# A change to a kernel

A Trainium2 kernel in Tile for eight cores. Each change is traced through the code before it is run; then its result is given, and at the end why.

## The inputs

From the reference program:

~~~python
kernel_name = 'mk_adaln_d1_jaxref_r4_eddf33'
~~~

The reference program's inputs, by name, type and shape, before any split over the cores:

~~~text
L0_attn_x: bfloat16 [16, 1024, 256]
L0_attn_q_w: bfloat16 [256, 256]
L0_attn_q_b: bfloat16 [256]
L0_attn_k_w: bfloat16 [256, 256]
L0_attn_k_b: bfloat16 [256]
L0_attn_v_w: bfloat16 [256, 256]
L0_attn_v_b: bfloat16 [256]
L0_attn_o_w: bfloat16 [256, 256]
L0_attn_o_b: bfloat16 [256]
L0_ffn_w_gate: bfloat16 [704, 256]
L0_ffn_w_up: bfloat16 [704, 256]
L0_ffn_w_down: bfloat16 [256, 704]
L0_c: bfloat16 [16, 256]
L0_wmod: bfloat16 [256, 1536]
~~~

## The kernel

This version passes the check below.

~~~python
import numpy as np
import concourse.bass as bass
import concourse.tile as tile
from concourse import mybir
from contextlib import ExitStack
F32 = mybir.dt.float32
BF = mybir.dt.bfloat16
F16 = mybir.dt.float16
I32 = mybir.dt.int32
I16 = mybir.dt.int16
ACT = mybir.ActivationFunctionType
OP = mybir.AluOpType
X = mybir.AxisListType.X
D, H, HD, S, I = 256, 16, 16, 1024, 704
CR = 63
def input_shard_spec():
    ax = ("core_a", "core_b", "hbm")
    return {
        "L0_attn_x": (ax, None, None),
        "L0_c": (ax, None),
        "L0_ffn_w_gate": (ax, None),
        "L0_ffn_w_up": (ax, None),
        "L0_ffn_w_down": (ax, None),
    }
def _consts(nc):
    slopes = np.array([(2.0 ** -0.5) * (2.0 ** -0.5) ** i for i in range(H)], np.float32)
    pos = np.arange(S, dtype=np.float32)
    ali = slopes[:, None] * pos[None, :]
    hi = ali.astype(np.float16)
    lo = (ali - hi.astype(np.float32)).astype(np.float16)
    kaug = np.zeros((2, 2, 16, 8, 512), np.float16)
    qaug = np.zeros((2, 16, 8, 512), np.float16)
    for h in range(H):
        for c in range(2):
            kaug[c, h % 2, 0, h // 2] = hi[h, 512 * c:512 * c + 512]
            kaug[c, h % 2, 1, h // 2] = lo[h, 512 * c:512 * c + 512]
            kaug[c, h % 2, 15, h // 2] = 1.0
        qaug[h % 2, 0, h // 2] = 1.0
        qaug[h % 2, 1, h // 2] = 1.0
    p = np.arange(64)[:, None]
    f = np.arange(128)[None, :]
    B = -60000.0
    msk = np.stack([np.where(f > p, B, 0.0), np.where(f > p + 64, B, 0.0),
                    np.where(p > f, B, 0.0), np.where(p + 64 > f, B, 0.0)], 1)
    msk = np.concatenate([msk, msk], 0).astype(np.float16)
    i64 = np.concatenate([np.eye(64), np.eye(64)], 0).astype(np.float16)
    c = {}
    c["kaug"] = nc.inline_tensor(kaug, name="c_kaug")
    c["qaug"] = nc.inline_tensor(qaug, name="c_qaug")
    c["msk"] = nc.inline_tensor(msk, name="c_msk")
    c["i64"] = nc.inline_tensor(i64, name="c_i64")
    c["id32"] = nc.inline_tensor(np.eye(128, dtype=np.float32), name="c_id32")
    c["id16"] = nc.inline_tensor(np.eye(128, dtype=np.float16), name="c_id16")
    c["nid16"] = nc.inline_tensor((-np.eye(128)).astype(np.float16), name="c_nid16")
    return c
class _Plan:
    def __init__(self):
        self.t = {"PE": 0.0, "ACT": 0.0, "DVE": 0.0, "POOL": 0.0}
        self.ready = {}
        self.last = {}
        self.cur = "main"
    def add(self, eng, cost, lat):
        same = self.last.get(self.cur) == eng and eng != "POOL"
        t0 = self.t[eng] if same else max(self.t[eng], self.ready.get(self.cur, 0.0))
        self.last[self.cur] = eng
        self.t[eng] = t0 + cost
        self.ready[self.cur] = t0 + cost + lat
def _n(ap):
    n = 1
    for d in ap.shape[1:]:
        n *= d
    return n
class _Eng:
    def __init__(self, eng, plan, key):
        self._e, self._p, self._k = eng, plan, key
    def __getattr__(self, name):
        f = getattr(self._e, name)
        if name in ("dma_start", "remote_dma_broadcast_einops"):
            return f
        p, k = self._p, self._k
        def call(*a, **kw):
            out = a[0]
            n = _n(out)
            if k == "PE":
                n = _n(kw["rhs"]) if "rhs" in kw else _n(out)
                half = kw.get("tile_position") is not None
                p.add(k, max(0.025, n * 0.0006) * (0.5 if half else 1.0), 0.15)
            elif k == "ACT":
                p.add(k, n * 0.000833 + 0.08, 0.15)
            elif k == "DVE":
                if name == "tensor_reduce":
                    c = _n(a[1]) * 0.00104 + 0.065
                elif name == "reciprocal":
                    c = n * 0.0083 + 0.06
                elif n < 100:
                    c = 0.07
                elif name == "tensor_scalar":
                    c = n * 0.0004 + 0.07
                elif out.dtype == F16:
                    c = n * 0.0007 + 0.06
                else:
                    c = n * 0.00104 + 0.07
                p.add(k, c, 0.08)
            else:
                c = n * 0.0011 + 0.25 if name == "tensor_scalar" else n * 0.0021 + 0.1
                p.add(k, c, 0.15)
            return f(*a, **kw)
        return call
def kernel(tc, ins, outs):
    nc = tc.nc
    plan = _Plan()
    V, G, A, PE = (_Eng(e, plan, k) for e, k in ((nc.vector, "DVE"), (nc.gpsimd, "POOL"), (nc.scalar, "ACT"), (nc.tensor, "PE")))
    SP = nc.sync
    consts = _consts(nc)
    x_in, c_in = ins["L0_attn_x"], ins["L0_c"]
    out = outs[0]
    with ExitStack() as es:
        cp = es.enter_context(tc.sbuf_pool(name="const", bufs=1))
        bp = es.enter_context(tc.sbuf_pool(name="batch", bufs=2))
        wp = es.enter_context(tc.sbuf_pool(name="work", bufs=2))
        pp = es.enter_context(tc.sbuf_pool(name="pexp", bufs=6))
        stp = es.enter_context(tc.psum_pool(name="st", bufs=3))
        op = es.enter_context(tc.psum_pool(name="acc", bufs=1))
        xp = es.enter_context(tc.psum_pool(name="mxp", bufs=2))
        mp = es.enter_context(tc.psum_pool(name="misc", bufs=2))
        def ps(shape, dt=F32):
            return mp.tile(shape, dt, name="mps", tag="mps")
        cs = cp.tile([2, D], BF, name="cs")
        SP.dma_start(cs[:], c_in[:, :])
        xs = []
        for b in range(2):
            xt = cp.tile([128, 8, D], BF, name=f"xt{b}")
            xs.append(xt)
        def load_x(b, q):
            SP.dma_start(xs[b][:, 4 * q:4 * q + 4, :], x_in[b, 512 * q:512 * q + 512, :].rearrange("(t p) f -> p t f", p=128))
        load_x(0, 0)
        wm = cp.tile([128, 2, 6 * D], BF, name="wm")
        A.dma_start(wm[:], ins["L0_wmod"].rearrange("(k p) f -> p k f", p=128))
        id32 = cp.tile([128, 128], F32, name="id32")
        id16 = cp.tile([128, 128], F16, name="id16")
        nid16 = cp.tile([128, 128], F16, name="nid16")
        msk = cp.tile([128, 4, 128], F16, name="msk")
        i64 = cp.tile([128, 64], F16, name="i64")
        A.dma_start(id32[:], consts["id32"][:, :])
        SP.dma_start(id16[:], consts["id16"][:, :])
        wns = {}
        for nm in ("k", "q", "v", "o"):
            wn = wp.tile([128, 2, D], BF, name="wn", bufs=2)
            (A if nm in "qk" else SP).dma_start(wn[:], ins[f"L0_attn_{nm}_w"].rearrange("(k p) f -> p k f", p=128))
            wns[nm] = wn
        bcol = cp.tile([128, 3, 2], BF, name="bcol")
        for i, nm in enumerate(("q", "k", "v")):
            SP.dma_start(bcol[:, i, :], ins[f"L0_attn_{nm}_b"].rearrange("(k p) -> p k", p=128))
        SP.dma_start(nid16[:], consts["nid16"][:, :])
        SP.dma_start(msk[:], consts["msk"][:, :, :])
        SP.dma_start(i64[:], consts["i64"][:, :])
        idb = cp.tile([128, 128], BF, name="idb")
        V.tensor_copy(idb[:], id16[:])
        zero = cp.tile([128, 136], F16, name="zero")
        V.memset(zero[:], 0.0)
        QA, KA, VA = {}, {}, {}
        def alloc_attn(b, c):
            qa = bp.tile([128, 8, 512], F16, name="QA", bufs=2)
            ka = bp.tile([128, 8, 512], F16, name="KA", bufs=3)
            va = bp.tile([128, 4, H, HD + 1], F16, name="VA", bufs=4)
            for j in range(2):
                SP.dma_start(qa[64 * j + 48:64 * j + 64, :, :], consts["qaug"][j, :, :, :])
                SP.dma_start(ka[64 * j + 48:64 * j + 64, :, :], consts["kaug"][c, j, :, :, :])
            G.memset(va[:, :, :, HD:HD + 1], 1.0)
            QA[b, c], KA[b, c], VA[b, c] = qa, ka, va
        ct = cp.tile([2, D], F32, name="ct")
        A.activation(ct[:], cs[:], ACT.Tanh, scale=0.5)
        V.scalar_tensor_tensor(ct[:], ct[:], 1.0, cs[:], op0=OP.add, op1=OP.mult)
        c2 = ct
        V.tensor_scalar(c2[:], ct[:], 128.0, None, op0=OP.mult)
        sT = cp.tile([128, 2, 2], F32, name="sT")
        p0 = ps([128, 2, 2])
        for k in range(2):
            PE.transpose(p0[:, k, :], c2[:, 128 * k:128 * k + 128], id32[0:2, 0:2])
        V.tensor_copy(sT[:], p0[:])
        sH = cp.tile([128, 2, 2], F16, name="sH")
        sL = cp.tile([128, 2, 2], F16, name="sL")
        V.tensor_copy(sH[:], sT[:])
        V.tensor_sub(sL[:], sT[:], sH[:])
        modT = cp.tile([128, 4, 2], F32, name="modT")
        for m in range(4):
            p0 = ps([128, 2])
            n = 0
            for k in range(2):
                for s_ in (sH, sL):
                    PE.matmul(p0[:], lhsT=wm[:, k, 128 * m:128 * m + 128], rhs=s_[:, k, :], start=n == 0, stop=n == 3)
                    n += 1
            V.tensor_scalar(modT[:, m, :], p0[:], 1.0 / 256, 1.0 if m >= 2 else 0.0, op0=OP.mult, op1=OP.add)
        ones = cp.tile([128, 128], F16, name="ones")
        V.memset(ones[:], 1.0)
        wT = {}
        def load_wT(nm):
            t = cp.tile([128, 2, D], BF, name=f"w{nm}T")
            p0 = ps([128, 2, D], BF)
            for k in range(2):
                for m in range(2):
                    PE.transpose(p0[:, k, 128 * m:128 * m + 128], wns[nm][:, m, 128 * k:128 * k + 128], idb[:])
            if nm == "q":
                A.activation(t[:], p0[:], ACT.Copy, scale=0.25)
            else:
                A.activation(t[:], p0[:], ACT.Copy)
            wT[nm] = t
        for nm in ("k", "q", "v"):
            load_wT(nm)
        bc32 = cp.tile([128, 3, 2], F32, name="bc32")
        V.tensor_copy(bc32[:], bcol[:])
        V.tensor_scalar(bc32[:, 0, :], bcol[:, 0, :], 0.25, None, op0=OP.mult)
        def ln_acc(mv, tiles, a, e):
            for i in range(a, e):
                st6 = wp.tile([128, 6], F32, name="st6", bufs=4)
                V.bn_stats(st6[:], tiles[i])
                V.bn_aggr(mv[:, i, :], st6[:])
        def ln_fin(mv, nt):
            v = wp.tile([128, 4], F32, name="lnv")
            y = wp.tile([128, 4], F32, name="lny")
            a = wp.tile([128, 4], F32, name="lna")
            nb = wp.tile([128, 4], F32, name="lnb")
            V.tensor_scalar(v[:, :nt], mv[:, :nt, 1], 1e-5, None, op0=OP.add)
            V.tensor_scalar(y[:, :nt].bitcast(I32), v[:, :nt].bitcast(I32), 1, None, op0=OP.logical_shift_right)
            V.tensor_scalar(y[:, :nt].bitcast(I32), y[:, :nt].bitcast(I32), -1.0, float(0x5F3759DF), op0=OP.mult, op1=OP.add)
            for _ in range(3):
                V.tensor_tensor(a[:, :nt], y[:, :nt], y[:, :nt], op=OP.mult)
                V.scalar_tensor_tensor(a[:, :nt], a[:, :nt], -0.5, v[:, :nt], op0=OP.mult, op1=OP.mult)
                V.scalar_tensor_tensor(y[:, :nt], a[:, :nt], 1.5, y[:, :nt], op0=OP.add, op1=OP.mult)
            V.scalar_tensor_tensor(nb[:, :nt], mv[:, :nt, 0], -1.0, y[:, :nt], op0=OP.mult, op1=OP.mult)
            return y, nb
        qk_ready = set()
        used = [0]
        pend1, pend2 = [], []
        freed = []
        def acq(k=0):
            while True:
                for t in [t for t in freed if t <= plan.t["PE"]]:
                    freed.remove(t)
                    used[0] -= 1
                if used[0] < (1 if pend1 else 2):
                    break
                yield
            used[0] += 1
        def rel(k=0):
            freed.append(plan.ready[plan.cur])
        def qkv(b, hf):
            sc = nc.dram_tensor(f"sc{b}{hf}", [2, 2, 256, 512], F16)
            tl = [xs[b][:, 4 * hf + t, :] for t in range(4)]
            mv = wp.tile([128, 4, 2], F32, name="mv", bufs=4)
            ln_acc(mv, tl, 0, 2)
            yield
            ln_acc(mv, tl, 2, 4)
            yield
            r, nb = ln_fin(mv, 4)
            hH = bp.tile([128, 2, 512], F16, name="hH")
            hL = bp.tile([128, 2, 512], F16, name="hL", bufs=1)
            nh = [wp.tile([128, 2, D], F32, name="hx", bufs=4) for _ in range(2)]
            for t in range(4):
                G.tensor_scalar(nh[t // 2][:, t % 2, :], tl[t], r[:, t:t + 1], nb[:, t:t + 1], op0=OP.mult, op1=OP.add)
            yield
            yield
            for k in range(2):
                yield from acq()
                p0 = ps([128, 512])
                for t in range(4):
                    PE.transpose(p0[:, 128 * t:128 * t + 128], nh[t // 2][:, t % 2, 128 * k:128 * k + 128], id32[:])
                yield
                h32 = wp.tile([128, 512], F32, name="h32")
                A.activation(hH[:, k, :], p0[:], ACT.Identity, bias=modT[:, k, b:b + 1], scale=modT[:, 2 + k, b:b + 1])
                A.activation(h32[:], p0[:], ACT.Identity, bias=modT[:, k, b:b + 1], scale=modT[:, 2 + k, b:b + 1])
                rel()
                (V if (b, hf) == (0, 0) else G).tensor_sub(hL[:, k, :], h32[:], hH[:, k, :])
                yield
            alloc_attn(b, hf)
            for nm, dst, i in (("k", KA[b, hf], 1), ("q", QA[b, hf], 0)):
                for m in range(2):
                    hi = wp.tile([128, 512], F16, name="hi", bufs=3)
                    lo = wp.tile([128, 512], F16, name="lo", bufs=3)
                    yield from acq()
                    p0 = ps([128, 512])
                    nn = 0
                    for s_ in (hH, hL):
                        for k in range(2):
                            PE.matmul(p0[:], lhsT=wT[nm][:, k, 128 * m:128 * m + 128], rhs=s_[:, k, :], start=nn == 0, stop=nn == 3)
                            nn += 1
                    yield
                    bias = bc32[:, i, m:m + 1]
                    A.activation(hi[:], p0[:], ACT.Identity, bias=bias)
                    if (b, hf) == (0, 0):
                        V.scalar_tensor_tensor(lo[:], p0[:], bias, hi[:], op0=OP.add, op1=OP.subtract)
                    else:
                        f32 = wp.tile([128, 512], F32, name="h32")
                        A.activation(f32[:], p0[:], ACT.Identity, bias=bias)
                        G.tensor_sub(lo[:], f32[:], hi[:])
                    rel()
                    SP.dma_start(sc[i, 0, 128 * m:128 * m + 128, :], hi[:])
                    SP.dma_start(sc[i, 1, 128 * m:128 * m + 128, :], lo[:])
                    yield
                for s_, w in enumerate((0, 1, 0) if nm == "k" else (0, 0, 1)):
                    for j in range(2):
                        (A if (b, hf) == (0, 0) and j else SP).dma_start(dst[64 * j + 16 * s_:64 * j + 16 * s_ + 16, :, :],
                                     sc[i, w, :, :].rearrange("(g j d) c -> j d g c", j=2, d=16)[j])
            for t2 in range(2):
                yield from acq()
                p0 = ps([128, 2, D])
                for t in range(2):
                    for k in range(2):
                        o = 128 * (2 * t2 + t)
                        PE.matmul(p0[:, t, :], lhsT=hH[:, k, o:o + 128], rhs=wT["v"][:, k, :], start=k == 0, stop=k == 1)
                yield
                A.activation(VA[b, hf][:, 2 * t2:2 * t2 + 2, :, 0:HD], p0[:].rearrange("p t (h d) -> p t h d", d=HD), ACT.Copy)
                rel()
                yield
            qk_ready.add((b, hf))
        def max_ops(b, c, g):
            qa = QA[b, c]
            W = c + 1
            mx = wp.tile([128, 2, 4, W], F32, name=f"mx{c}", bufs=4)
            out_ = []
            def op(t, cc, j):
                nk = 512 if cc < c else 128 * (t + 1)
                last = cc == c
                px = xp.tile([128, 512], F32, name="xps")
                o = 64 * j
                PE.matmul(px[:, :nk], lhsT=qa[o:o + CR, g, 128 * t:128 * t + 128], rhs=KA[b, cc][o:o + CR, g, 0:nk],
                          start=True, stop=not last, tile_position=(o, 0), skip_group_check=True)
                if last:
                    for u in range(2):
                        PE.matmul(px[:, nk - 128 + 64 * u:nk - 64 + 64 * u], lhsT=msk[o:o + 64, 2 + u, :], rhs=i64[o:o + 64, :],
                                  start=False, stop=u == 1, tile_position=(o, 0), skip_group_check=True)
                V.tensor_reduce(mx[:, j, t, cc:cc + 1], px[:, :nk], axis=X, op=OP.max)
            def fin0():
                m16 = wp.tile([128, 8], F16, name="m16", bufs=6)
                if W == 1:
                    V.tensor_copy(m16[:], mx[:].rearrange("p j t w -> p (j t w)"))
                else:
                    V.tensor_tensor(m16[:].rearrange("p (j t) -> p j t", j=2), mx[:, :, :, 0], mx[:, :, :, 1], op=OP.max)
                return m16
            def fin1(m16):
                pT = ps([8, 128])
                PE.matmul(pT[:], lhsT=m16[:], rhs=nid16[:], start=True, stop=True)
                return pT
            def fin2(pT):
                mT = wp.tile([8, 128], F16, name="mT")
                V.tensor_copy(mT[:], pT[:])
                for j in range(2):
                    SP.dma_start(qa[64 * j + CR:64 * j + CR + 1, g, :], mT[4 * j:4 * j + 4, :])
            return [(op, t, cc, j) for t in range(4) for cc in range(W) for j in range(2)], fin0, fin1, fin2
        Os, Ps, Abs = {}, {}, {}
        def qk_exp(b, c, g, kt):
            qa = QA[b, c]
            q0 = max(0, 128 * kt - 512 * c)
            n = 512 - q0
            ka = KA[b, kt // 4]
            kc = 128 * (kt % 4)
            sts = [stp.tile([128, 512], F32, name="sps") for j in range(2)]
            PE.matmul(sts[0][:], lhsT=id16[:], rhs=msk[:].rearrange("p a b -> p (a b)"), start=True, stop=True, skip_group_check=True)
            for j in range(2):
                o = 64 * j
                PE.matmul(sts[j][:, :n], lhsT=ka[o:o + 64, g, kc:kc + 128], rhs=qa[o:o + 64, g, q0:512],
                          start=True, stop=kt < 4 * c, tile_position=(o, 0), skip_group_check=True)
            if kt >= 4 * c:
                for u in range(2):
                    for j in range(2):
                        o = 64 * j
                        PE.matmul(sts[j][:, 64 * u:64 * u + 64], lhsT=msk[o:o + 64, u, :], rhs=i64[o:o + 64, :], start=False,
                                  stop=u == 1, tile_position=(o, 0), skip_group_check=True)
            pj = []
            for j in range(2):
                P = pp.tile([128, 512], BF, name="P")
                A.activation(P[:, :n], sts[j][:, :n], ACT.Exp)
                pj.append(P)
            Ps[b, c, g, kt] = pj
        def pv(b, c, g, kt):
            q0 = max(0, 128 * kt - 512 * c)
            if kt == 0:
                O = op.tile([128, 4, 2, HD + 1], F32, name="O")
                Os[b, c, g] = O
                PE.matmul(O[:].rearrange("p a b c -> p (a b c)"), lhsT=zero[:, 0:128], rhs=zero[:, 0:136], start=True, stop=False, skip_group_check=True)
            O = Os[b, c, g]
            pj = Ps.pop((b, c, g, kt))
            for j in range(2):
                for qt in range(q0 // 128, 4):
                    off = 128 * qt - q0
                    PE.matmul(O[:, qt, j, :], lhsT=pj[j][:, off:off + 128], rhs=VA[b, kt // 4][:, kt % 4, 2 * g + j, :],
                              start=False, stop=kt == 4 * c + qt, skip_group_check=True)
            if kt == 4 * c + 3:
                Ab = Abs[b, c]
                R = wp.tile([128, 4, 2], F32, name="R")
                V.reciprocal(R[:], O[:, :, :, HD])
                V.tensor_tensor(Ab[:, :, 32 * g:32 * g + 32].rearrange("p t (j d) -> p t j d", j=2), O[:, :, :, 0:HD],
                                R[:].unsqueeze(3).broadcast_to([128, 4, 2, HD]), op=OP.mult)
        C22 = float(2 ** 22)
        def quant32(src, dst, P, nb):
            mx = wp.tile([128, 32], F32, name="qmx", bufs=4)
            rs = wp.tile([128, 32], F32, name="qrs", bufs=4)
            V.tensor_reduce(mx[:P, :nb], src, axis=X, op=OP.max, apply_absolute_value=True)
            yield
            V.tensor_scalar(mx[:P, :nb], mx[:P, :nb], (1.0 + 2.0 ** -22) / 6.0, 1e-12, op0=OP.mult, op1=OP.max)
            yield
            V.reciprocal(rs[:P, :nb], mx[:P, :nb])
            y = wp.tile([128, 32, 16], F32, name="qy", bufs=4)
            m = wp.tile([128, 32, 16], F32, name="qm", bufs=4)
            q = y
            G.tensor_tensor(y[:P, :nb], src, rs[:P, :nb].unsqueeze(2).broadcast_to([P, nb, 16]), op=OP.mult)
            yield
            yield
            V.tensor_scalar(m[:P, :nb].bitcast(I32), y[:P, :nb].bitcast(I32), 0x7F800000, None, op0=OP.bitwise_and)
            yield
            V.tensor_scalar(m[:P, :nb], m[:P, :nb], 1.0, 1.5 * C22, op0=OP.max, op1=OP.mult)
            G.tensor_tensor(y[:P, :nb], y[:P, :nb], m[:P, :nb], op=OP.add)
            G.tensor_tensor(q[:P, :nb], y[:P, :nb], m[:P, :nb], op=OP.subtract)
            G.tensor_tensor(dst, q[:P, :nb], mx[:P, :nb].unsqueeze(2).broadcast_to([P, nb, 16]), op=OP.mult)
            yield
            yield
            yield
        def quant16(src, dst, nb):
            mx = wp.tile([128, 44], F32, name="hmx", bufs=4)
            rs = wp.tile([128, 44], F32, name="hrs", bufs=4)
            V.tensor_reduce(mx[:, :nb], src, axis=X, op=OP.max, apply_absolute_value=True)
            yield
            V.tensor_scalar(mx[:, :nb], mx[:, :nb], 1.0 / 6.0, 1e-12, op0=OP.mult, op1=OP.max)
            yield
            V.reciprocal(rs[:, :nb], mx[:, :nb])
            y = wp.tile([128, 44, 16], F16, name="hy", bufs=4)
            m = wp.tile([128, 44, 16], F16, name="hm", bufs=4)
            G.tensor_tensor(y[:, :nb], src, rs[:, :nb].unsqueeze(2).broadcast_to([128, nb, 16]), op=OP.mult)
            yield
            yield
            V.tensor_scalar(m[:, :nb].bitcast(I16), y[:, :nb].bitcast(I16), 0x7C00, None, op0=OP.bitwise_and)
            yield
            V.tensor_scalar(m[:, :nb], m[:, :nb], 1.0, 768.0, op0=OP.max, op1=OP.mult)
            yield
            V.tensor_tensor(y[:, :nb], y[:, :nb], m[:, :nb], op=OP.add)
            yield
            V.tensor_tensor(y[:, :nb], y[:, :nb], m[:, :nb], op=OP.subtract)
            G.tensor_tensor(dst, y[:, :nb], mx[:, :nb].unsqueeze(2).broadcast_to([128, nb, 16]), op=OP.mult)
            yield
            yield
        NW = 2 * 88 * 2 + 6 * 32
        wall = cp.tile([128, 8, NW], F16, name="wall")
        def ffn_weights():
            wmine = cp.tile([128, NW], F16, name="wmine")
            G.memset(wmine[:], 0.0)
            for i, nm in enumerate(("gate", "up")):
                wn = wp.tile([88, D], BF, name="fwn")
                SP.dma_start(wn[:], ins[f"L0_ffn_w_{nm}"][:, :])
                wq = wp.tile([88, D], F16, name="fwq")
                yield from quant32(wn[:].rearrange("p (a e) -> p a e", e=16), wq[:].rearrange("p (a e) -> p a e", e=16), 88, 16)
                yield from acq()
                p0 = ps([128, 2, 88], F16)
                for k in range(2):
                    PE.transpose(p0[:, k, :], wq[:, 128 * k:128 * k + 128], id16[:88, :88])
                yield
                V.tensor_copy(wmine[:, 176 * i:176 * i + 176], p0[:].rearrange("p k n -> p (k n)"))
                rel()
                yield
            wn = wp.tile([32, I], BF, name="fwn2", bufs=1)
            SP.dma_start(wn[:], ins["L0_ffn_w_down"][:, :])
            wq = wp.tile([32, I], F16, name="fwq2", bufs=1)
            for u in range(2):
                sl = slice(352 * u, 352 * u + 352)
                yield from quant32(wn[:, sl].rearrange("p (a e) -> p a e", e=16), wq[:, sl].rearrange("p (a e) -> p a e", e=16), 32, 22)
            yield from acq()
            p0 = ps([128, 6, 32], F16)
            for k in range(6):
                P = 128 if k < 5 else 64
                PE.transpose(p0[:P, k, :], wq[:, 128 * k:128 * k + P], id16[:32, :32])
            yield
            V.tensor_copy(wmine[:, 352:352 + 160], p0[:, 0:5, :].rearrange("p k n -> p (k n)"))
            V.tensor_copy(wmine[:64, 512:544], p0[:64, 5, :])
            rel()
            yield
            stack = ExitStack()
            cc = stack.enter_context(tc.collective(replica_groups=[list(range(8))], shared_outs=[wall[:]], sems=1))
            (recv,) = cc.sems
            yield
            cc.remote_dma_broadcast_einops(wall[:], wmine[:], remote_sem=recv, repeat="R p f -> S p R f")
            for _ in range(12):
                yield
            cc.wait_inc(recv, 16, acquire=[wall[:]])
            stack.close()
            wall_ok[0] = True
            yield
        wall_ok = [False]
        def w_gu(i, k, q):
            return wall[:, 2 * q:2 * q + 2, 176 * i + 88 * k:176 * i + 88 * k + 88]
        rowmod, woG, boG = {}, [], []
        def rowmods():
            sHB = wp.tile([128, 2, 2, 128], F16, name="xq", bufs=4)
            sLB = wp.tile([128, 2, 2, 128], F16, name="xq", bufs=4)
            sH32 = cp.tile([128, 2, 2], F32, name="sH32")
            sL32 = cp.tile([128, 2, 2], F32, name="sL32")
            G.tensor_copy(sH32[:], sH[:])
            G.tensor_copy(sL32[:], sL[:])
            for k in range(2):
                for b in range(2):
                    G.tensor_scalar(sHB[:, k, b, :], ones[:], sH32[:, k, b:b + 1], None, op0=OP.mult)
                    G.tensor_scalar(sLB[:, k, b, :], ones[:], sL32[:, k, b:b + 1], None, op0=OP.mult)
            for b in range(2):
                for sec, nm in ((2, "ga"), (3, "sb"), (4, "cb"), (5, "gb")):
                    yield from acq()
                    p0 = ps([128, D])
                    n = 0
                    for k in range(2):
                        for s_ in (sHB, sLB):
                            PE.matmul(p0[:], lhsT=s_[:, k, b, :], rhs=wm[:, k, D * sec:D * sec + D], start=n == 0, stop=n == 3)
                            n += 1
                    yield
                    t = cp.tile([128, D], F32, name=f"{nm}{b}")
                    if nm == "sb":
                        A.activation(t[:], p0[:], ACT.Copy, scale=1.0 / 256)
                    elif nm == "cb":
                        A.activation(t[:], p0[:], ACT.Copy, scale=1.0 / 256, bias=1.0)
                    else:
                        sg = wp.tile([128, D], F32, name="y0", bufs=3)
                        mg = wp.tile([128, D], F32, name="y0", bufs=3)
                        A.activation(t[:], p0[:], ACT.Copy, scale=1.0 / 256)
                        V.tensor_scalar(sg[:], t[:], 0.0, 2.0, op0=OP.is_ge, op1=OP.mult)
                        V.scalar_tensor_tensor(mg[:], t[:], -1.0, t[:], op0=OP.mult, op1=OP.max)
                        V.tensor_scalar(mg[:], mg[:], 0.25, None, op0=OP.max)
                        V.scalar_tensor_tensor(t[:], sg[:], -1.0, mg[:], op0=OP.add, op1=OP.mult)
                    rowmod[nm, b] = t
                    rel()
                    yield
            yield from acq()
            load_wT("o")
            rel()
            obr = cp.tile([1, D], BF, name="obr")
            SP.dma_start(obr[:], ins["L0_attn_o_b"][:].unsqueeze(0))
            one1 = cp.tile([1, 128], BF, name="one1")
            V.memset(one1[:], 1.0)
            bvB = cp.tile([128, 2, 128], BF, name="bvB")
            for k in range(2):
                G.tensor_scalar(bvB[:, k, :], ones[:], bc32[:, 2, k:k + 1], None, op0=OP.mult)
            yield from acq()
            pbo = ps([128, D])
            PE.matmul(pbo[:], lhsT=one1[:], rhs=obr[:], start=True, stop=False)
            for k in range(2):
                PE.matmul(pbo[:], lhsT=bvB[:, k, :], rhs=wT["o"][:, k, :], start=False, stop=k == 1)
            for b in range(2):
                t = wp.tile([128, D], F32, name="y0", bufs=3)
                V.tensor_tensor(t[:], pbo[:], rowmod["ga", b][:], op=OP.mult)
                bh = cp.tile([1, D], F16, name=f"boH{b}")
                bl = cp.tile([1, D], F16, name=f"boL{b}")
                V.tensor_copy(bh[:], t[0:1, :])
                V.tensor_sub(bl[:], t[0:1, :], bh[:])
                hl = cp.tile([2, D], F16, name=f"boG{b}")
                SP.dma_start(hl[0:1, :], bh[:])
                SP.dma_start(hl[1:2, :], bl[:])
                boG.append(hl)
            rel()
            yield
            for b in range(2):
                wo = cp.tile([128, 2, D], F16, name=f"woG{b}")
                for k in range(2):
                    G.tensor_tensor(wo[:, k, :], wT["o"][:, k, :], rowmod["ga", b][:], op=OP.mult)
                woG.append(wo)
                yield
        def bcn(t, n):
            return t[:].unsqueeze(1).broadcast_to([128, n, D])
        def ffn(b, c, t0, n, pa=None, bk=0):
            pa = pa or ps
            Ab = Abs[b, c]
            x1 = bp.tile([128, 2, D], F32, name="x1", bufs=4)
            yield from acq(bk)
            pT = pa([128, 2, 2, 128], F16)
            for t in range(n):
                for k in range(2):
                    PE.transpose(pT[:, t, k, :], Ab[:, t0 + t, 128 * k:128 * k + 128], id16[:])
            yield
            aT = bp.tile([128, 2, 2, 128], F16, name="aT", bufs=3)
            A.activation(aT[:, :n], pT[:, :n], ACT.Copy)
            rel(bk)
            yield
            yield from acq(bk)
            p0 = pa([128, 2, D])
            for t in range(n):
                PE.matmul(p0[:, t, :], lhsT=idb[:], rhs=xs[b][:, 4 * c + t0 + t, :], start=True, stop=False)
                PE.matmul(p0[:, t, :], lhsT=ones[0:2, :], rhs=boG[b][:], start=False, stop=False)
                for k in range(2):
                    PE.matmul(p0[:, t, :], lhsT=aT[:, t, k, :], rhs=woG[b][:, k, :], start=False, stop=k == 1)
            yield
            A.activation(x1[:, :n, :], p0[:, :n, :], ACT.Copy)
            rel(bk)
            yield
            mv = wp.tile([128, 4, 2], F32, name="mv", bufs=4)
            ln_acc(mv, [x1[:, t, :] for t in range(n)], 0, n)
            yield
            r, nb = ln_fin(mv, n)
            h2 = wp.tile([128, 2, D], F32, name="hx", bufs=4)
            for t in range(n):
                G.tensor_scalar(h2[:, t, :], x1[:, t, :], r[:, t:t + 1], nb[:, t:t + 1], op0=OP.mult, op1=OP.add)
            G.tensor_tensor(h2[:, :n], h2[:, :n], bcn(rowmod["cb", b], n), op=OP.mult)
            G.tensor_tensor(h2[:, :n], h2[:, :n], bcn(rowmod["sb", b], n), op=OP.add)
            yield
            yield
            yield
            xq = wp.tile([128, 2, D], F16, name="xq", bufs=4)
            yield from quant32(h2[:, :n].rearrange("p t (a e) -> p (t a) e", e=16), xq[:, :n].rearrange("p t (a e) -> p (t a) e", e=16), 128, 16 * n)
            yield from acq(bk)
            pT = pa([128, 2, 2, 128], F16)
            for t in range(n):
                for k in range(2):
                    PE.transpose(pT[:, t, k, :], xq[:, t, 128 * k:128 * k + 128], id16[:])
            yield
            xT = bp.tile([128, 2, 2, 128], F16, name="xT", bufs=4)
            A.activation(xT[:, :n], pT[:, :n], ACT.Copy)
            rel(bk)
            yield
            ym = bp.tile([128, 2, D], BF, name="ym", bufs=4)
            yms[b, c, t0] = ym
            hhs = {}
            def gu(t):
                while nhh[0] == 4:
                    yield
                nhh[0] += 1
                hh = wp.tile([128, I], F16, name="hh", bufs=4)
                hhs[t] = hh
                for q in range(4):
                    yield from acq(bk)
                    pg = pa([128, 2, 176])
                    for i in range(2):
                        for k in range(2):
                            PE.matmul(pg[:, i, :].rearrange("p (r n) -> p r n", r=2), lhsT=xT[:, t, k, :], rhs=w_gu(i, k, q), start=k == 0, stop=k == 1)
                    yield
                    th = wp.tile([128, 176], F32, name="th")
                    A.activation(th[:], pg[:, 0, :], ACT.Tanh, scale=0.5)
                    V.scalar_tensor_tensor(th[:], th[:], 1.0, pg[:, 0, :], op0=OP.add, op1=OP.mult)
                    V.tensor_tensor(hh[:, 176 * q:176 * q + 176], th[:], pg[:, 1, :], op=OP.mult)
                    rel(bk)
                    yield
            def rest(t):
                hq = hhs[t]
                yield from quant16(hhs[t][:].rearrange("p (a e) -> p a e", e=16), hq[:].rearrange("p (a e) -> p a e", e=16), 44)
                yield from acq(bk)
                pT2 = pa([128, 6, 128], F16)
                for k in range(6):
                    P = 128 if k < 5 else 64
                    PE.transpose(pT2[:P, k, :], hq[:, 128 * k:128 * k + P], id16[:])
                yield
                hT = wp.tile([128, 6, 128], F16, name="hT", bufs=4)
                A.activation(hT[:, 0:5, :], pT2[:, 0:5, :], ACT.Copy)
                A.activation(hT[:64, 5, :], pT2[:64, 5, :], ACT.Copy)
                rel(bk)
                yield
                yield from acq(bk)
                p0 = pa([128, D])
                for k in range(6):
                    P = 128 if k < 5 else 64
                    PE.matmul(p0[:].rearrange("p (r n) -> p r n", r=8), lhsT=hT[:P, k, :], rhs=wall[:P, :, 352 + 32 * k:384 + 32 * k], start=k == 0, stop=k == 5)
                yield
                y0 = wp.tile([128, D], F32, name="y0", bufs=3)
                A.activation(y0[:], p0[:], ACT.Copy, scale=0.5)
                rel(bk)
                G.tensor_tensor(y0[:], y0[:], rowmod["gb", b][:], op=OP.mult)
                G.tensor_tensor(ym[:, t, :], y0[:], x1[:, t, :], op=OP.add)
                nhh[0] -= 1
            yield from gu(0)
            if n == 1:
                yield from rest(0)
            else:
                a, e = gu(1), rest(0)
                while a or e:
                    if a and next(a, 1):
                        a = None
                    if e and next(e, 1):
                        e = None
                    yield
                yield from rest(1)
            ready.append((b, c, t0, n))
        yms, ready = {}, []
        nhh = [0]
        def gathers():
            while True:
                if not ready:
                    yield
                    continue
                b, c, t0, ns = ready.pop(0)
                ym = yms[b, c, t0]
                every = nc.dram_tensor(f"ev{b}{c}{t0}", [8, 128, ns * D], BF)
                stack = ExitStack()
                cc = stack.enter_context(tc.collective(replica_groups=[list(range(8))], shared_outs=[every[:, :, :]], sems=1))
                (recv,) = cc.sems
                yield
                cc.remote_dma_broadcast_einops(every[:, :, :], ym[:, :ns, :].rearrange("p t f -> p (t f)"), remote_sem=recv, repeat="R p f -> S R p f")
                for _ in range(10 if not tail[0] else 0):
                    yield
                cc.wait_inc(recv, 16, acquire=[every[:, :, :]])
                stack.close()
                r0 = 512 * c + 128 * t0
                for r in range(8):
                    SP.dma_start(out[2 * r + b, r0:r0 + 128 * ns, :].rearrange("(t p) f -> p t f", p=128), every[r, :, :].rearrange("p (t f) -> p t f", f=D))
                yield
        tail = [False]
        def run(*gens):
            for g_ in gens:
                yield from g_
        def waitfor(cond):
            while not cond():
                yield
        def lazy(f, *a):
            yield from f(*a)
        steps = [(b, c, g, kt) for b in range(2) for c in range(2) for g in range(8) for kt in range(4 * c + 4)]
        first = {}
        for i, (b, c, g, kt) in enumerate(steps):
            if kt == 0:
                first[b, c, g] = i
        LAT = 14
        load_x(0, 1)
        plan.cur = "P"
        for _ in qkv(0, 0):
            plan.t["PE"] = max(plan.t.values()) + 0.1
        load_x(1, 0)
        load_x(1, 1)
        done_chunks = set()
        att = lambda b, c: (lambda: (b, c) in done_chunks)
        maxq = []
        groups = [(b, c, g) for b in range(2) for c in range(2) for g in range(8)]
        gi = [0]
        def pull_group():
            b, c, g = groups[gi[0]]
            gi[0] += 1
            ops, fin0, fin1, fin2 = max_ops(b, c, g)
            ln, S0 = 4 * c + 4, first[b, c, g]
            for k, o in enumerate(ops):
                maxq.append([S0 - LAT - ln + (k + 1) * ln / len(ops), o, (b, c, g, fin0, fin1, fin2) if k == len(ops) - 1 else None])
        crow = {}
        def max_fin(force=False):
            if pend2 and (force or plan.ready["fin"] <= plan.t["PE"]):
                plan.cur = "fin"
                key, f, pT = pend2.pop(0)
                f(pT)
                rel()
                crow[key] = plan.ready["fin"] + 2.9
                return True
            for t in [t for t in freed if t <= plan.t["PE"]]:
                freed.remove(t)
                used[0] -= 1
            if pend1 and not pend2 and used[0] < 2 and (force or pend1[0][3] <= plan.t["PE"]):
                key, f1, f2, _, m16 = pend1.pop(0)
                plan.cur = "fin"
                plan.ready["fin"] = 0.0
                used[0] += 1
                pend2.append((key, f2, f1(m16)))
                return True
            return False
        ring = [0.0, 0.0]
        def do_max(i, force=False):
            if not maxq:
                if gi[0] == len(groups) or groups[gi[0]][:2] not in qk_ready:
                    return False
                pull_group()
            if len(pend1) >= 3 or maxq[0][0] > i or not (force or ring[0] <= plan.t["PE"]):
                return False
            plan.cur = "mx"
            plan.ready["mx"] = ring.pop(0)
            _, (f, *arg), fin = maxq.pop(0)
            f(*arg)
            ring.append(plan.ready["mx"])
            if fin:
                m16 = fin[3]()
                pend1.append((fin[:3], fin[4], fin[5], plan.ready["mx"], m16))
            return True
        pro = run(rowmods(), ffn_weights())
        plan.cur = "P"
        while do_max(-10, True):
            while max_fin(True):
                pass
            plan.cur = "P"
            plan.t["PE"] = max(plan.t.values()) + 0.1
            for _ in range(2):
                next(pro, None)
        while max_fin(True) or pend1:
            plan.t["PE"] = max(plan.t.values()) + 0.1
        plan.cur = "P"
        for _ in pro:
            plan.t["PE"] = max(plan.t.values()) + 0.1
        t0_ = max(plan.t.values())
        for k in plan.t:
            plan.t[k] = t0_
        streams = {
            "Q": run(qkv(0, 1), waitfor(att(0, 0)), lazy(qkv, 1, 0), waitfor(att(0, 1)), lazy(qkv, 1, 1)),
            "A": run(waitfor(lambda: (0, 0) in done_chunks and wall_ok[0] and len(woG) == 2), lazy(ffn, 0, 0, 0, 2), waitfor(att(0, 1)),
                     lazy(ffn, 0, 1, 0, 2), waitfor(att(1, 0)), lazy(ffn, 1, 0, 0, 2)),
            "B": run(waitfor(lambda: (0, 0) in done_chunks and wall_ok[0] and len(woG) == 2), lazy(ffn, 0, 0, 2, 2), waitfor(att(0, 1)),
                     lazy(ffn, 0, 1, 2, 2), waitfor(att(1, 0)), lazy(ffn, 1, 0, 2, 2)),
            "G": gathers(),
        }
        def idle():
            now = plan.t["PE"]
            plan.t["PE"] = min([t for t in [*plan.ready.values(), *freed] if t > now], default=now + 0.2)
        def pump(names):
            some = False
            for nm in names:
                if nm in streams and plan.ready.get(nm, 0) <= plan.t["PE"] + 0.05:
                    plan.cur = nm
                    before = dict(plan.t)
                    if next(streams[nm], 1) is not None:
                        del streams[nm]
                    some |= before != plan.t
            return some
        def fill(i, until, need):
            while plan.t["PE"] < until:
                order.reverse()
                if not (max_fin() or do_max(i) or pump(["Q", "R"] + order)):
                    now = plan.t["PE"]
                    if now >= need:
                        break
                    plan.t["PE"] = min([t for t in [*plan.ready.values(), *freed, need] if t > now + 0.02], default=need)
        with tc.manual_schedule(engines={mybir.EngineType.PE, mybir.EngineType.Activation, mybir.EngineType.DVE, mybir.EngineType.Pool}):
            prev = None
            order = ["A", "B"]
            exps = [0.0] * 3
            for i, st_ in enumerate(steps):
                b, c, g, kt = st_
                if g == 0 and kt == 0:
                    Abs[b, c] = bp.tile([128, 4, D], F16, name="Ab")
                if kt == 0:
                    while (b, c, g) not in crow:
                        if not max_fin(True) and not do_max(i + 99, True):
                            if not pump(["Q", "R", "A", "B"]):
                                idle()
                gate = max(exps[1], crow[b, c, g] if kt == 0 else 0.0)
                fill(i, gate, gate)
                key = f"s{i}"
                plan.cur = key
                plan.ready[key] = gate
                qk_exp(*st_)
                exps = [exps[2], plan.t["ACT"] - 0.45, plan.t["ACT"]]
                start = plan.t["PE"]
                next(streams["G"])
                need = plan.ready[pkey] if prev else 0.0
                until = max(start + 1.2, need)
                fill(i, until, until if (b, c) != (0, 0) else need)
                if prev:
                    plan.cur = pkey
                    pv(*prev)
                    if prev[2:] == (7, 4 * prev[1] + 3):
                        done_chunks.add(prev[:2])
                prev, pkey = st_, key
            plan.cur = pkey
            pv(*prev)
            done_chunks.add((1, 1))
            tail[0] = True
            todo = [0, 1, 2, 3]
            while len(streams) > 1 or ready or todo:
                while todo and len(streams) < 5:
                    t = todo.pop(0)
                    streams[f"T{t}"] = ffn(1, 1, t, 1)
                names = [n_ for n_ in streams if n_ != "G"]
                if not pump(names):
                    idle()
                next(streams["G"])
            for k in range(3):
                next(streams["G"])
~~~

## The check

Each version is built for the chip and then run in the instruction-level simulator with its race detector on. The run must end, and the outputs must be finite and agree with the reference within bounds. A version can fail by a data race, a semaphore race, a deadlock, NaN or inf, wrong values, a read of memory that it has not written, or a refusal by the build. The simulator fills memory that was never written with NaN and refuses most reads of bytes that still belong to an earlier tile. Tile gives a tile its slot at its first write; tiles of one tag take their slots in the order in which the code first writes them, while other ready work may be reordered; a deadlock over slots is found when the kernel is built.

## Change 1, to the kernel above

~~~diff
--- before.py
+++ after.py
@@ -215,35 +215,48 @@
                 st6 = wp.tile([128, 6], F32, name="st6", bufs=4)
                 V.bn_stats(st6[:], tiles[i])
                 V.bn_aggr(mv[:, i, :], st6[:])
+        tail, fast = [False], [True]
+        def step():
+            if tail[0]:
+                yield
         def ln_fin(mv, nt):
-            v = wp.tile([128, 4], F32, name="lnv")
-            y = wp.tile([128, 4], F32, name="lny")
-            a = wp.tile([128, 4], F32, name="lna")
-            nb = wp.tile([128, 4], F32, name="lnb")
+            v = wp.tile([128, 4], F32, name="lnv", bufs=4)
+            y = wp.tile([128, 4], F32, name="lny", bufs=4)
+            a = wp.tile([128, 4], F32, name="lna", bufs=4)
+            nb = wp.tile([128, 4], F32, name="lnb", bufs=4)
             V.tensor_scalar(v[:, :nt], mv[:, :nt, 1], 1e-5, None, op0=OP.add)
+            yield from step()
             V.tensor_scalar(y[:, :nt].bitcast(I32), v[:, :nt].bitcast(I32), 1, None, op0=OP.logical_shift_right)
+            yield from step()
             V.tensor_scalar(y[:, :nt].bitcast(I32), y[:, :nt].bitcast(I32), -1.0, float(0x5F3759DF), op0=OP.mult, op1=OP.add)
             for _ in range(3):
+                yield from step()
                 V.tensor_tensor(a[:, :nt], y[:, :nt], y[:, :nt], op=OP.mult)
+                yield from step()
                 V.scalar_tensor_tensor(a[:, :nt], a[:, :nt], -0.5, v[:, :nt], op0=OP.mult, op1=OP.mult)
+                yield from step()
                 V.scalar_tensor_tensor(y[:, :nt], a[:, :nt], 1.5, y[:, :nt], op0=OP.add, op1=OP.mult)
+            yield from step()
             V.scalar_tensor_tensor(nb[:, :nt], mv[:, :nt, 0], -1.0, y[:, :nt], op0=OP.mult, op1=OP.mult)
             return y, nb
         qk_ready = set()
-        used = [0]
+        used = [0, 0, 0]
+        cap = [2, 2, 3]
         pend1, pend2 = [], []
-        freed = []
+        freed = [[], [], []]
+        def drop(k):
+            for t in [t for t in freed[k] if t <= plan.t["PE"]]:
+                freed[k].remove(t)
+                used[k] -= 1
         def acq(k=0):
             while True:
-                for t in [t for t in freed if t <= plan.t["PE"]]:
-                    freed.remove(t)
-                    used[0] -= 1
-                if used[0] < (1 if pend1 else 2):
+                drop(k)
+                if used[k] < (1 if pend1 and k == 0 else cap[k]):
                     break
                 yield
-            used[0] += 1
+            used[k] += 1
         def rel(k=0):
-            freed.append(plan.ready[plan.cur])
+            freed[k].append(plan.ready[plan.cur])
         def qkv(b, hf):
             sc = nc.dram_tensor(f"sc{b}{hf}", [2, 2, 256, 512], F16)
             tl = [xs[b][:, 4 * hf + t, :] for t in range(4)]
@@ -252,7 +265,7 @@
             yield
             ln_acc(mv, tl, 2, 4)
             yield
-            r, nb = ln_fin(mv, 4)
+            r, nb = yield from ln_fin(mv, 4)
             hH = bp.tile([128, 2, 512], F16, name="hH")
             hL = bp.tile([128, 2, 512], F16, name="hL", bufs=1)
             nh = [wp.tile([128, 2, D], F32, name="hx", bufs=4) for _ in range(2)]
@@ -409,8 +422,9 @@
             V.tensor_scalar(m[:P, :nb].bitcast(I32), y[:P, :nb].bitcast(I32), 0x7F800000, None, op0=OP.bitwise_and)
             yield
             V.tensor_scalar(m[:P, :nb], m[:P, :nb], 1.0, 1.5 * C22, op0=OP.max, op1=OP.mult)
-            G.tensor_tensor(y[:P, :nb], y[:P, :nb], m[:P, :nb], op=OP.add)
-            G.tensor_tensor(q[:P, :nb], y[:P, :nb], m[:P, :nb], op=OP.subtract)
+            E = V if fast[0] else G
+            E.tensor_tensor(y[:P, :nb], y[:P, :nb], m[:P, :nb], op=OP.add)
+            E.tensor_tensor(q[:P, :nb], y[:P, :nb], m[:P, :nb], op=OP.subtract)
             G.tensor_tensor(dst, q[:P, :nb], mx[:P, :nb].unsqueeze(2).broadcast_to([P, nb, 16]), op=OP.mult)
             yield
             yield
@@ -570,7 +584,7 @@
                 for k in range(2):
                     PE.transpose(pT[:, t, k, :], Ab[:, t0 + t, 128 * k:128 * k + 128], id16[:])
             yield
-            aT = bp.tile([128, 2, 2, 128], F16, name="aT", bufs=3)
+            aT = bp.tile([128, 2, 2, 128], F16, name="aT", bufs=4)
             A.activation(aT[:, :n], pT[:, :n], ACT.Copy)
             rel(bk)
             yield
@@ -588,12 +602,12 @@
             mv = wp.tile([128, 4, 2], F32, name="mv", bufs=4)
             ln_acc(mv, [x1[:, t, :] for t in range(n)], 0, n)
             yield
-            r, nb = ln_fin(mv, n)
+            r, nb = yield from ln_fin(mv, n)
             h2 = wp.tile([128, 2, D], F32, name="hx", bufs=4)
             for t in range(n):
                 G.tensor_scalar(h2[:, t, :], x1[:, t, :], r[:, t:t + 1], nb[:, t:t + 1], op0=OP.mult, op1=OP.add)
             G.tensor_tensor(h2[:, :n], h2[:, :n], bcn(rowmod["cb", b], n), op=OP.mult)
-            G.tensor_tensor(h2[:, :n], h2[:, :n], bcn(rowmod["sb", b], n), op=OP.add)
+            (V if tail[0] else G).tensor_tensor(h2[:, :n], h2[:, :n], bcn(rowmod["sb", b], n), op=OP.add)
             yield
             yield
             yield
@@ -654,8 +668,9 @@
                 y0 = wp.tile([128, D], F32, name="y0", bufs=3)
                 A.activation(y0[:], p0[:], ACT.Copy, scale=0.5)
                 rel(bk)
-                G.tensor_tensor(y0[:], y0[:], rowmod["gb", b][:], op=OP.mult)
-                G.tensor_tensor(ym[:, t, :], y0[:], x1[:, t, :], op=OP.add)
+                E = V if tail[0] else G
+                E.tensor_tensor(y0[:], y0[:], rowmod["gb", b][:], op=OP.mult)
+                E.tensor_tensor(ym[:, t, :], y0[:], x1[:, t, :], op=OP.add)
                 nhh[0] -= 1
             yield from gu(0)
             if n == 1:
@@ -693,7 +708,6 @@
                 for r in range(8):
                     SP.dma_start(out[2 * r + b, r0:r0 + 128 * ns, :].rearrange("(t p) f -> p t f", p=128), every[r, :, :].rearrange("p (t f) -> p t f", f=D))
                 yield
-        tail = [False]
         def run(*gens):
             for g_ in gens:
                 yield from g_
@@ -735,9 +749,7 @@
                 rel()
                 crow[key] = plan.ready["fin"] + 2.9
                 return True
-            for t in [t for t in freed if t <= plan.t["PE"]]:
-                freed.remove(t)
-                used[0] -= 1
+            drop(0)
             if pend1 and not pend2 and used[0] < 2 and (force or pend1[0][3] <= plan.t["PE"]):
                 key, f1, f2, _, m16 = pend1.pop(0)
                 plan.cur = "fin"
@@ -790,7 +802,7 @@
         }
         def idle():
             now = plan.t["PE"]
-            plan.t["PE"] = min([t for t in [*plan.ready.values(), *freed] if t > now], default=now + 0.2)
+            plan.t["PE"] = min([t for t in [*plan.ready.values(), *sum(freed, [])] if t > now], default=now + 0.2)
         def pump(names):
             some = False
             for nm in names:
@@ -808,7 +820,8 @@
                     now = plan.t["PE"]
                     if now >= need:
                         break
-                    plan.t["PE"] = min([t for t in [*plan.ready.values(), *freed, need] if t > now + 0.02], default=need)
+                    plan.t["PE"] = min([t for t in [*plan.ready.values(), *sum(freed, []), need] if t > now + 0.02], default=need)
+        fast[0] = False
         with tc.manual_schedule(engines={mybir.EngineType.PE, mybir.EngineType.Activation, mybir.EngineType.DVE, mybir.EngineType.Pool}):
             prev = None
             order = ["A", "B"]
@@ -843,12 +856,14 @@
             plan.cur = pkey
             pv(*prev)
             done_chunks.add((1, 1))
-            tail[0] = True
+            tail[0] = fast[0] = True
+            pools = (ps, lambda sh, dt=F32: xp.tile(sh, dt, name="xps"), lambda sh, dt=F32: stp.tile(sh, dt, name="sps"))
             todo = [0, 1, 2, 3]
             while len(streams) > 1 or ready or todo:
                 while todo and len(streams) < 5:
                     t = todo.pop(0)
-                    streams[f"T{t}"] = ffn(1, 1, t, 1)
+                    k = (0, 1, 2, 2)[t]
+                    streams[f"T{t}"] = ffn(1, 1, t, 1, pools[k], k)
                 names = [n_ for n_ in streams if n_ != "G"]
                 if not pump(names):
                     idle()
~~~

### Trace

1. The hunks in order.
   - `tail` moves above `ln_fin`, and `fast` and `step()` are added there. `ln_fin` becomes a generator, and tags lnv, lny, lna, lnb get 4 slots instead of 2.
   - `used`, `cap` and `freed` become three counters; `drop(k)` retires entries, and `acq`/`rel` index by k.
   - `qkv` and `ffn` take `yield from ln_fin`.
   - `quant32` does its add and subtract on `V` when `fast[0]`.
   - aT goes from 3 to 4 slots.
   - The `sb` add, the `gb` multiply and the ym add go to `V` in the tail.
   - `max_fin`, `idle` and `fill` use `drop(0)` and `sum(freed, [])`.
   - `fast[0] = False` comes before the manual schedule; both flags are True in the tail.
   - T0 uses mps, T1 xps, T2 and T3 sps.

2. Names and generators. `tail` is made before `step`, `ffn` and `gathers` run, and the later `tail = [False]` is gone, so a single list is shared. With `tail[0]` False, `step()` returns without yielding and `ln_fin` runs through as before. Both callers receive `y, nb` through `yield from`. `quant32` reads `fast[0]` when it reaches that line: True in the prologue, False in the attention loop, True in the tail. The kernel-level `k` set by `k = (0, 1, 2, 2)[t]` is not read by any generator, since each binds its own k or bk.

3. The ln tags in the tail. Could a fifth live tile ask for a slot before the first is released in code order? New streams are added only while `len(streams) < 5`, with G one of them, so at most four others live. If A and B still run `ffn(1,0,..)`, only T0 and T1 start beside them. Each stream owns one v, y, a, nb set from `ln_fin` to the `G.tensor_scalar` lines right after, so four slots hold four sets. A next set of the same tag begins only when an earlier stream has passed its last read. `mv` also has bufs=4 and now lives across yields until nb is written; four streams again fit. With two slots this interleaving would not fit, which is what the hunk's bufs=4 covers.

4. Among the other tiles held across yields, x1, aT, xT, hx, xq, qmx, qy, qm, hmx, hy, hm and hT have four each. An n=2 stream runs `gu(1)` beside `rest(0)`, but only one quantiser at a time. `y0` has three and `th` two, but each is written and consumed with no yield between. `hh` is limited by `nhh[0] == 4`. The counts hold.

5. ym, which lives until its broadcast. The ten ym tiles share 4 slots: the fifth waits until one of the first four is released. If the slots free in the order of the first writes, T0 is the seventh and needs (0,1,0); T2 is the ninth and needs A's (1,0,0); T3 needs B's. Does moving the write from Pool to DVE make a cycle? `gathers()` takes ready entries in order and advances every tail loop trip, two trips per gather. T2 has dozens of yields (four quarters of `gu`, two quantisers) before its ym write. When T2 starts late because A or B still holds a stream place, it has even further to go after A appends to `ready`. The broadcast of A is therefore emitted earlier and depends on A's write, not on T2's. No cycle appears.

6. The PSUM pools. mxp has 2 banks, st 3, misc 2, acc 1: eight banks already. Do the lambdas open a new tag? They pass `name="xps"` and `name="sps"`, the names used by `max_ops` and by the list comprehension in `qk_exp`; elsewhere `name="hx"` is likewise shared between a list and `h2`. Largest requests: p0 [128,2,256] F32 = 2048 B, pT2 6·128·2 = 1536 B, pg 2·176·4 = 1408 B, pT 1024 B. Each is within one 2 KiB bank, so no bank is added.

7. Occupancy of those banks. T1 holds one xps tile at a time, cap 2. T2 and T3 hold at most two sps tiles, cap 3. Counters start at 0 although the loop used those banks, but every `V.tensor_reduce` and `ACT.Exp` reading them is already issued earlier in the code, so release precedes the new first write in order. `rel(bk)` follows the last read in every case, for example after both `V` lines in `gu`. For the last step's `sts`, the Exp precedes the tail; a slot wait there is satisfiable.

8. Accumulation in the new banks. Each p0 or pg group opens with start=True and runs to stop before the next group in its bank opens: i=0 finishes k=1 before i=1. The Trainium skill's PSUM page says that first flag clears the whole bank's bits, not data, so a finished group keeps its sums. Old partial scores are overwritten. Reads cover `[:, :n]` and `:64` for the sixth block, exactly the written parts.

9. Engines of the moved ops. y, m, h2, y0, ym, x1 and rowmod are all SBUF, starting at partition 0. The VectorE page gives fp32 internal compute, so adding 1.5·2^22 times the scale and subtracting rounds as intended, with the intermediate stored to an fp32 y. P is 88, 32 or 128. The next `G.tensor_tensor(dst, ...)` reads q, an alias of y, a dependence Tile tracks across DVE and Pool. Inputs of every moved DVE op start in the same quadrant.

10. Progress of the clock. `idle` and `fill` flatten the lists; used[k] drops when the freed time is at or below PE, and `idle` advances to exactly such times. The `pend1 and k == 0` limit keeps the old rule for mps. No endless Python loop follows.

11. SBUF growth: eight 32-byte ln slots = 256 B, aT 1024 B, 1280 B together. Totals per partition, padded to 32 B: const 47584 (xt 8192, wall 8704, rowmod 8192, wm 6144, wT 4096 and the rest); batch 80384 (QA 16384, KA 24576, VA 8704, hH and hL 6144, x1 8192, aT, xT, ym, Ab 4096 each); work 77824 (qy and qm 16384, hy and hm 11264, hx 8192, hi and lo 6144, hT 6144, hh 5632, the rest 24064); pexp 6144. Sum 211936. The Trainium skill's SBUF page gives about 208 KiB usable, about 212,800 B, leaving about 900 B. It fits, narrowly; the printed lines show no other allocation.

12. Weighing. No step reached a fault. The riskiest new access is T2's and T3's first write into the sps banks; the earlier-issued Exp reads and `cap = [2, 2, 3]` close it. The narrow space total is the remaining doubt. The forecast is a pass.

Verdict before the run: it passes the check (chance of passing: 80 in 100).

### Result

The version passed the check.

## Why change 1 passed

A near version deadlocked:

~~~text
concourse.bass_interp.DeadlockException: Deadlock detected!
Tile lnv_7901 (needed by I-7905, InstTensorScalarPtr from kernel.py::107) is waiting for a slot of tag 'lnv' (without tag= or offset=, a tile's tag is its name) of pool 'work' (bufs=2); all of that tag's slots are held by lnv_7874, lnv_7879.
If the tiles on a line above must be live at the same time, raise bufs= for their tag or give some of them another tag.
Core 0, ins I-7917, InstTensorScalarPtr from kernel.py::107 deadlocked waiting for instruction I-7905, InstTensorScalarPtr from kernel.py::107 to start in instruction I-7917
[cut]
~~~

From that version to this one:

~~~diff
--- before.py
+++ after.py
@@ -221,8 +221,8 @@
                 yield
         def ln_fin(mv, nt):
-            v = wp.tile([128, 4], F32, name="lnv")
-            y = wp.tile([128, 4], F32, name="lny")
-            a = wp.tile([128, 4], F32, name="lna")
-            nb = wp.tile([128, 4], F32, name="lnb")
+            v = wp.tile([128, 4], F32, name="lnv", bufs=4)
+            y = wp.tile([128, 4], F32, name="lny", bufs=4)
+            a = wp.tile([128, 4], F32, name="lna", bufs=4)
+            nb = wp.tile([128, 4], F32, name="lnb", bufs=4)
             V.tensor_scalar(v[:, :nt], mv[:, :nt, 1], 1e-5, None, op0=OP.add)
             yield from step()
@@ -585,5 +585,5 @@
                     PE.transpose(pT[:, t, k, :], Ab[:, t0 + t, 128 * k:128 * k + 128], id16[:])
             yield
-            aT = bp.tile([128, 2, 2, 128], F16, name="aT", bufs=3)
+            aT = bp.tile([128, 2, 2, 128], F16, name="aT", bufs=4)
             A.activation(aT[:, :n], pT[:, :n], ACT.Copy)
             rel(bk)
~~~

The place most likely to break is the `ln*` tiles in the tail. After the change `ln_fin` contains `yield from step()`, which yields only once `tail[0]` is True. A stream can then pause after writing `v` with its reads of `v`, `y`, `a` and `nb` still to be emitted, while other `ffn` streams write theirs. `while todo and len(streams) < 5` counts G, so at most four such streams are live.

The near version kept the default `bufs=2`. Its message says that lnv_7901 (I-7905) waits for a slot of `lnv` while lnv_7874 and lnv_7879 hold both. Likely these are three streams paused inside `ln_fin`. The third's first write stands ahead of the holders' later reads in the manual schedule, and the printed line has I-7917 waiting for I-7905 to start. The printed message does not show the rest of the cycle.

`bufs=4` on lnv, lny, lna and lnb gives one set per possible stream. The repair also raises aT from 3 to 4 slots; the message does not name aT, so the run does not show whether that line was needed. The rule is the check's slot rule together with the message's "must be live at the same time". In the kernel before the change two slots were enough because `ln_fin` had no yield: a set was written and, with the `G.tensor_scalar` lines right after it, last read in one burst. Tile found the deadlock, so the near version yields no program for a chip.

The trace in hindsight. Step 3 decided it: it counted four streams against four slots and stated that two would not fit, which the near version's message bears out for `lnv`. Step 12 ranked the `sps` banks as the riskiest new access; the near version's message names `lnv` instead, one of the `ln*` tags that step 3 had already closed. Step 11's sums recount to 47584 + 80384 + 77824 + 6144 = 211936 bytes, about 900 below the usable total of about 212,800, and the pass settles that doubt for the build. It also settles step 5's question of a cycle over ym, likewise for the build.

To carry over. When yields are put inside a helper that several interleaved generators call under a manual schedule, count how many generators can be paused between a tile's first write and its last read, and check that the tag's `bufs` covers that number.
